# A change to a kernel

A Trainium2 kernel in raw Bass. Each change is traced through the code before it is run; then its result is given, and at the end why.

## The inputs

The reference program's inputs, by name, type and shape:

~~~text
L0_attn_x: float32 [32, 256, 128]
L0_attn_conv_w: float32 [4, 1, 128]
L0_attn_conv_b: float32 [128]
L0_attn_Wp: float32 [128, 128]
L0_attn_bp: float32 [128]
L0_attn_Ws: float32 [128, 64]
L0_attn_bs: float32 [64]
L0_attn_A_log: float32 [64]
L0_attn_dt_log: float32 [64]
L0_attn_Wo: float32 [64, 128]
L0_attn_bo: float32 [128]
L0_ffn_Wr: float32 [128, 64]
L0_ffn_br: float32 [64]
L0_ffn_Wup: float32 [64, 128, 32]
L0_ffn_bup: float32 [64, 32]
L0_ffn_Wgate: float32 [64, 128, 32]
L0_ffn_bgate: float32 [64, 32]
L0_ffn_Wdown: float32 [64, 32, 128]
L0_ffn_bdown: float32 [64, 128]
L0_c: float32 [32, 128]
L0_wmod: float32 [128, 768]
~~~

## The kernel

This version passes the check below. Parts that the changes do not touch are left out, as marked.

~~~python
from contextlib import ExitStack
import concourse.bass as bass
from concourse import mybir
F32 = mybir.dt.float32
F16 = mybir.dt.float16
I32 = mybir.dt.int32
ALU = mybir.AluOpType
ACT = mybir.ActivationFunctionType
AX = mybir.AxisListType
P = 128
CONSTS = ["ident", "ones", "same_half", "before", "from_half0", "shift_up", "pair_sum", "rank"]
CLAMP = 30.0
W_SCALE = 32.0
FS_SCALE = 4096.0
class Chain:
    def __init__(self, eng, sem, start=0):
        self.eng, self.sem, self.n = eng, sem, start
    def add(self, ins):
        ins.then_inc(self.sem, 1)
        self.n = self.n + 1
    def then_wait(self, ins):
        self.add(ins)
        self.eng.wait_ge(self.sem, self.n)
def wait_pairs(eng, sem, n):
    if not isinstance(n, int) or n > 0:
        eng.wait_ge(sem, n)
def adaln_kernel(nc, x, Wp, Ws, Wo, Wr, br, Wup, Wgate, Wdown, bdown, c, wmod, params, consts, sel_const, out):
    B, L, D = x.shape
    N = Ws.shape[1]
    E = Wr.shape[1]
    H = Wup.shape[1] // E
    TAPS = params.shape[1] - 6 - 2 * (E * H // P)
    PAIRS = B // 2
    PT = 2 * L
# ... lines 35 to 40 stand in the diff
    NG = HALF // G
    EPS = 1e-5
    PAD = TAPS - 1
    ROW = L + PAD
    with ExitStack() as ctx:
        def sb(name, shape, dt=F32):
            return ctx.enter_context(nc.sbuf_tensor(name, shape, dt))
        def sem(name):
            return ctx.enter_context(nc.semaphore(name))
        bank = [ctx.enter_context(nc.psum_tensor(f"bank{k}", [P, 512], F32)) for k in range(8)]
        xres = sb("xres", [P, PAIRS * PT])
# ... lines 52 to 58 stand in the diff
        down_hi, down_lo = sb("down_hi", [P, CH * P], F16), sb("down_lo", [P, CH * P], F16)
        mod = sb("mod", [P, 6, B])
        ga_bo = sb("ga_bo", [P, B])
        sort_a, sort_b, sort_c = sb("sort_a", [P, HALF]), sb("sort_b", [P, HALF]), sb("sort_c", [P, HALF])
        wtap = sb("wtap", [P, TAPS, 2 * N])
        wp_sb, ws_sb = sb("wp_sb", [P, 2 * N]), sb("ws_sb", [P, N])
# ... lines 65 to 72 left out
        ssm = sb("ssm", [P, 24])
        c_sb, cs_sb, cT = sb("c_sb", [B, D]), sb("cs_sb", [B, D]), sb("cT", [P, B])
        tmp6 = sb("tmp6", [P, 3, 2 * B])
        bias_p = sb("bias_p", [P, 2])
        decay_row = sb("decay_row", [P, L])
        tick = sb("tick", [P, 2])
        stat, mv = sb("stat", [P, 2, TILES, 6]), sb("mv", [P, 2, TILES, 2])
        rstd = sb("rstd", [P, 2, 5, TILES])
        s1_buf = [sort_c[:, 6 * D + k * PT:6 * D + (k + 1) * PT] for k in range(6)]
# ... lines 82 to 100 stand in the diff
            k = CONSTS.index(name)
# ... lines 102 to 109 stand in the diff
        biasp_done, setup_step, prep_done, ssm_step, ssm_done = (
            sem(n) for n in ("biasp_done", "setup_step", "prep_done", "ssm_step", "ssm_done"))
# ... lines 112 to 119 stand in the diff
            sem(n) for n in ("tr3_done", "h2_ready", "split_step", "split_done", "router_done"))
        sm_step, shifted, exp_done, norm_done, sc_ready, tr4_done, s_ready = (
            sem(n) for n in ("sm_step", "shifted", "exp_done", "norm_done", "sc_ready", "tr4_done", "s_ready"))
        sort_step, swap_in, route_step, cnt_ready, cnt_summed = (
# ... lines 124 to 129 stand in the diff
            sem(n) for n in ("up_done", "gate_done", "fsb_done", "silu_done", "gated", "weighted", "hi_ready",
                             "lo_ready", "down_done"))
        out_done, o_ready, tr5_done, fin_ready, stored = (
            sem(n) for n in ("out_done", "o_ready", "tr5_done", "fin_ready", "stored"))
        x_view = x.rearrange("(h j) (s p) d -> j h p s d", h=2, p=P)
        out_view = out.rearrange("(h j) (s p) d -> j h p s d", h=2, p=P)
        def pair_cols(t, i, w=PT):
            return t[:, bass.ds(i * w, w)]
# ... lines 138 to 155 left out
        MERGE = []
        j = HALF // 2
        while j >= G:
            MERGE.append((apart, j))
            j //= 2
# ... lines 161 to 166 stand in the diff
            def load(dst, src):
                sp_eng.dma_start(dst, src).then_inc(params_in, 16)
            load(cst[:], consts)
            load(c_sb[:], c)
            load(sort_c[:, 0:6 * D], wmod)
# ... lines 172 to 189 left out
            for piece in range(2):
                cut = slice(piece * HALF // 2, (piece + 1) * HALF // 2)
# ... lines 192 to 205 left out
        t1_ps, proj_ps, u_ps, o_ps, t2_ps, t3_ps, lg_ps, t4_ps = bank
        @block.gpsimd
        def _(pool):
            zeros = Chain(pool, zeroed)
            for t in (wo_a[N:P, :], wo_b[0:N, :], bd_a[E:P, :], bd_b[0:E, :], hT[:]):
                zeros.then_wait(nc.gpsimd.memset(t, 0.0))
            steps = Chain(pool, wsplit_step)
# ... lines 213 to 215 left out
            for raw_k, (w, hi, lo) in enumerate(raw):
                steps.then_wait(nc.gpsimd.tensor_scalar(w, w, W_SCALE, None, ALU.mult))
                steps.then_wait(nc.gpsimd.tensor_copy(hi[:], w))
                nc.gpsimd.tensor_tensor(lo[:], w, hi[:], ALU.subtract).then_inc(wsplit_done, 1)
                pool.wait_ge(wsplit_done, raw_k + 1)
            with pool.Fori(0, PAIRS) as i:
                pool.wait_ge(h2_ready, i + 1)
                nc.gpsimd.tensor_copy(pair_cols(h2_hi, i), h2[:]).then_inc(split_step, 1)
                pool.wait_ge(split_step, i + 1)
# ... lines 225 to 230 stand in the diff
            setup = Chain(dve, setup_step)
            dve.wait_ge(params_in, N_PARAMS)
            for k in range(TAPS):
                setup.add(V.tensor_scalar(wtap[:, k, :], wp_sb[:], conv_sb[:, k:k + 1], None, ALU.mult))
            setup.add(V.tensor_scalar(ssm[:, 4:6], ssm_in[:, 1:3], CLAMP, None, ALU.min))
            V.tensor_scalar(ssm[:, 6:8], ssm_in[:, 1:3], CLAMP, 0.0, ALU.subtract, ALU.max).then_inc(ssm_step, 1)
            dve.wait_ge(ssm_done, 2)
            dve.wait_ge(ssm_step, 1)
            setup.then_wait(V.tensor_tensor(ssm[:, 12:14], ssm[:, 6:8], ssm[:, 10:12], ALU.add))
            setup.then_wait(V.tensor_tensor(ssm[:, 14:15], ssm[:, 12:13], ssm[:, 13:14], ALU.mult))
            setup.then_wait(V.tensor_scalar(ssm[:, 15:16], ssm[:, 14:15], -1.0, 1.0, ALU.mult, ALU.add))
# ... lines 242 to 266 left out
            def stats(i, which):
                v = pair_cols(xres, i).rearrange("p (t d) -> p t d", d=D)
                steps = Chain(dve, stat_step[which], i * TILES)
# ... lines 270 to 274 left out
                for t in range(TILES):
                    last = V.bn_aggr(mv[:, which, t, :], stat[:, which, t, :])
                last.then_inc(mv_ready[which], 1)
            def stats1(i):
                dve.wait_ge(x_in, 32 * i + 32)
                stats(i, 0)
            def norm(i, which, xn, xn_read):
                v = pair_cols(xres, i).rearrange("p (t d) -> p t d", d=D)
                r, var = rstd[:, which], mv[:, which, :, 1]
                dve.wait_ge(rs_ready[which], i + 1)
                steps = Chain(dve, norm_step[which], i * 4)
                steps.then_wait(V.tensor_tensor(r[:, 2, :], r[:, 1, :], r[:, 1, :], ALU.mult))
                steps.then_wait(V.scalar_tensor_tensor(r[:, 3, :], var, EPS, r[:, 2, :], ALU.add, ALU.mult))
                steps.then_wait(V.tensor_scalar(r[:, 2, :], r[:, 3, :], -0.5, 1.5, ALU.mult, ALU.add))
                steps.then_wait(V.tensor_tensor(r[:, 4, :], r[:, 1, :], r[:, 2, :], ALU.mult))
                wait_pairs(dve, xn_read, i)
                for t in range(TILES):
                    last = V.tensor_scalar(xn[:, t, :], v[:, t, :], mv[:, which, t, 0:1], r[:, 4, t:t + 1],
                                           ALU.subtract, ALU.mult)
# ... lines 294 to 306 stand in the diff
            def residual(i):
                dve.wait_ge(tr2_done, i + 1)
                V.tensor_tensor(pair_cols(xres, i), t2_ps[:], pair_cols(xres, i), ALU.add).then_inc(resid_done, 1)
                dve.wait_ge(resid_done, i + 1)
                stats(i, 1)
            def softmax_shift(i):
                dve.wait_ge(router_done, i + 1)
                steps = Chain(dve, sm_step, i * 4)
                steps.then_wait(V.tensor_tensor(lg[:], lg_ps[:, 0:TILES * E].rearrange("p (t e) -> p t e", e=E),
                                                br_row[:].unsqueeze(1).to_broadcast([P, TILES, E]), ALU.add))
                steps.then_wait(V.tensor_reduce(smx[:, 0, :], lg[:], AX.X, ALU.max))
                V.tensor_tensor(lgm[:], lg[:], smx[:, 0, :].unsqueeze(2).to_broadcast([P, TILES, E]),
                                ALU.subtract).then_inc(shifted, 1)
            def softmax_scale(i):
                dve.wait_ge(exp_done, i + 1)
                steps = Chain(dve, sm_step, i * 4 + 2)
                steps.then_wait(V.tensor_reduce(smx[:, 1, :], exl[:], AX.X, ALU.add))
                steps.then_wait(V.reciprocal(smx[:, 2, :], smx[:, 1, :]))
# ... lines 325 to 342 stand in the diff
            def exchange(pair_of, k, src, dst):
                a, b = pair_of(src, k)
                oa, ob = pair_of(dst, k)
                V.tensor_tensor(oa, a, b, ALU.max).then_inc(sort_step, 1)
                V.tensor_tensor(ob, a, b, ALU.min).then_inc(sort_step, 1)
            for m, (pair_of, k) in enumerate(plan):
# ... lines 349 to 351 left out
                src = bufs[m % 2]
            dve.wait_ge(swap_in, 64)
            V.tensor_tensor(merged_in[0:E, :], src[0:E, :], sort_c[0:E, HALF - 1::-1], ALU.max).then_inc(sort_step, 1)
            V.tensor_tensor(merged_in[E:P, :], src[E:P, :], sort_c[E:P, HALF - 1::-1], ALU.min).then_inc(sort_step, 1)
            n += 2
            dve.wait_ge(sort_step, n)
            src, dst = merged_in, src
            for pair_of, k in MERGE:
                exchange(pair_of, k, src, dst)
                n += 2
                dve.wait_ge(sort_step, n)
                src, dst = dst, src
            blocks = src[:].rearrange("p (q g) -> p q g", g=G)
            work = dst
# ... lines 366 to 390 stand in the diff
            route.then_wait(V.tensor_scalar(equal, gsum[:], theta, None, ALU.is_equal, ALU.add, accum_out=rc[:, 3:4]))
            V.tensor_copy(rc[:, 4:6], rc[:, 2:4]).then_inc(tie_ready, 1)
            dve.wait_ge(tie_done, 1)
            route.then_wait(V.tensor_copy(gw[:, 3, :], bank[1][:, 0:NG]))
            route.then_wait(V.tensor_tensor_scan(gw[:, 4, :], gw[:, 3, :], gw[:, 3, :], 0.0, ALU.bypass, ALU.add)
                            if False else
                            V.tensor_tensor_scan(gw[:, 4, :], const("ones")[:, 0:NG], gw[:, 3, :], 0.0, ALU.mult, ALU.add))
            route.then_wait(V.tensor_tensor(gw[:, 4, :], gw[:, 4, :], gw[:, 3, :], ALU.subtract))
            route.then_wait(V.tensor_tensor(gw[:, 4, :], gw[:, 4, :], bank[2][:, 0:NG], ALU.add))
            route.then_wait(V.tensor_copy(rc[:, 6:8], bank[3][:, 0:2]))
            route.then_wait(V.tensor_tensor(rc[:, 12:13], rc[:, 6:7], rc[:, 7:8], ALU.add))
            route.then_wait(V.tensor_scalar(rc[:, 12:13], rc[:, 12:13], -1.0, float(BUDGET), ALU.mult, ALU.add))
            route.then_wait(V.scalar_tensor_tensor(gw[:, 5, :], gw[:, 4, :], rc[:, 12:13], equal, ALU.is_lt, ALU.mult))
            route.then_wait(V.tensor_tensor(gw[:, 5, :], gw[:, 5, :], above, ALU.add))
            V.tensor_reduce(rc[:, 13:14], gw[:, 5, :], AX.X, ALU.add).then_inc(rsum_ready, 1)
            dve.wait_ge(rsum_done, 1)
            route.then_wait(V.tensor_copy(rc[:, 14:15], bank[4][:, 0:1]))
            route.then_wait(V.tensor_scalar(gw[:, 0, :], const("rank"), rc[:, 14:15], 2.0, ALU.is_ge, ALU.mult))
            route.then_wait(V.tensor_tensor(gw[:, 0, :], gw[:, 0, :], gmin[:], ALU.max))
            V.tensor_reduce(rc[:, 8:9], gw[:, 0, :], AX.X, ALU.min).then_inc(vswap_ready, 1)
# ... lines 411 to 436 stand in the diff
                dst = fs2[:, bass.ds((i % 2) * PT, PT)]
# ... lines 438 to 451 stand in the diff
                    dve.wait_ge(gate_done, g + 1)
# ... lines 453 to 477 stand in the diff
            A = nc.scalar.activation
            s.dma_start(sort_a[:, 0:2048], Wup).then_inc(w_in, 16)
            s.dma_start(sort_a[:, 2048:4096], Wgate).then_inc(w_in, 16)
            s.dma_start(sort_b[:, 0:2048], Wdown).then_inc(w_in, 16)
            s.wait_ge(params_in, N_PARAMS)
            A(cs_sb[:], c_sb[:], ACT.Silu).then_inc(c_silu, 1)
            s.preload_act_table_set("natural_log_exp_and_others")
            s.wait_ge(ssm_step, 1)
            A(ssm[:, 8:10], ssm[:, 4:6], ACT.Exp).then_inc(ssm_done, 1)
# ... lines 487 to 489 left out
            def rstd_guess(i, which):
                s.wait_ge(mv_ready[which], i + 1)
                A(rstd[:, which, 0, :], mv[:, which, :, 1], ACT.Ln, bias=eps_c).then_inc(rs_step[which], 1)
                s.wait_ge(rs_step[which], i + 1)
                A(rstd[:, which, 1, :], rstd[:, which, 0, :], ACT.Exp, scale=-0.5).then_inc(rs_ready[which], 1)
            def modulate(dst, src, i, m_scale, m_shift):
                for h in range(2):
                    b = bass.ds(i + h * PAIRS, 1)
                    last = A(dst[h], src[:, h * L:(h + 1) * L], ACT.Identity, bias=m_shift[:, b], scale=m_scale[:, b])
                return last
            def affine1(i):
# ... lines 501 to 516 stand in the diff
                s.wait_ge(gate_step, 2 * i + 2)
                for h in range(2):
                    cut, rows = slice(h * L, (h + 1) * L), slice(h * N, (h + 1) * N)
                    last = A(qd[rows, :], ln_c[N:P, cut], ACT.Exp, scale=-1.0)
                last.then_inc(gates_ready, 1)
            def gate_attention(i):
                s.wait_ge(wo_done, i + 1)
                wait_pairs(s, tr2_done, i)
                modulate([att[:, h * L:(h + 1) * L] for h in range(2)], o_ps, i, mod[:, 2, :], ga_bo[:]).then_inc(att_ready, 1)
            def affine2(i):
                s.wait_ge(tr3_done, i + 1)
                wait_pairs(s, router_done, i)
                wait_pairs(s, split_done, i)
                modulate([h2[:, h * L:(h + 1) * L] for h in range(2)], t3_ps, i, mod[:, 4, :], mod[:, 3, :]).then_inc(h2_ready, 1)
            def softmax_exp(i):
                s.wait_ge(shifted, i + 1)
                A(exl[:], lgm[:], ACT.Exp).then_inc(exp_done, 1)
# ... lines 534 to 551 stand in the diff
                A(dst[0:E, 0:L], fsn[0:E, :], ACT.Copy, scale=FS_SCALE)
                A(dst[0:E, L:PT], fsn[E:P, :], ACT.Copy, scale=FS_SCALE)
                A(fs_h1[E:P, :], fsn[E:P, :], ACT.Copy, scale=FS_SCALE).then_inc(fs_hi_ready, 1)
# ... lines 555 to 561 stand in the diff
                for h in range(2):
                    last = A(oT[:, h * L:(h + 1) * L], bank[6][:, h * L:(h + 1) * L], ACT.Copy,
                             scale=mod[:, 5, bass.ds(i + h * PAIRS, 1)])
                last.then_inc(o_ready, 1)
            def experts(i, first=False, last=False):
                for k in range(CH):
                    g = i * CH + k
                    s.wait_ge(up_done, g + 1)
                    wait_pairs(s, gated, g - 1)
                    A(sl[:, k % 2, :], bank[k % 2][:], ACT.Silu, bias=bup_c[:, k:k + 1],
                      scale=1.0 / W_SCALE).then_inc(silu_done, 1)
                    if not (first and k == 0):
# ... lines 574 to 580 stand in the diff
            with s.Fori(1, PAIRS - 1) as i:
                experts(i)
            experts(PAIRS - 1, last=True)
            high_part(PAIRS * CH - 1, CH - 1)
            gate_experts(PAIRS - 1)
        @block.tensor
        def _(pe):
            M = nc.tensor.matmul
            T = nc.tensor.transpose
# ... lines 590 to 594 left out
            for m in range(6):
                last = M(bank[1][:, m * B:(m + 1) * B], sort_c[:, m * D:(m + 1) * D], cT[:], start=True, stop=True)
            last.then_inc(mod_done, 1)
            pe.wait_ge(prep_done, 1)
            pe.wait_ge(zeroed, 5)
            def turn1(i):
                pe.wait_ge(xn_ready[0], i + 1)
                wait_pairs(pe, h_ready, i)
                for t in range(TILES):
                    last = T(t1_ps[:, t * P:(t + 1) * P], xn1[:, t, :], ident)
# ... lines 605 to 611 stand in the diff
                             start=(k == 0), stop=(k == TAPS - 1))
                last.then_inc(proj_done, 1)
            def attention_out(i):
                pe.wait_ge(y_ready, i + 1)
                wait_pairs(pe, att_ready, i)
                M(o_ps[:, 0:L], wo_a[:], y[:], start=True, stop=True)
                M(o_ps[:, L:PT], wo_b[:], y[:], start=True, stop=True).then_inc(wo_done, 1)
            def turn2(i):
                pe.wait_ge(att_ready, i + 1)
                wait_pairs(pe, resid_done, i)
                for t in range(TILES):
                    last = T(t2_ps[:, t * P:(t + 1) * P], att[:, t * P:(t + 1) * P], ident)
                last.then_inc(tr2_done, 1)
            def turn3(i):
                pe.wait_ge(xn_ready[1], i + 1)
                wait_pairs(pe, h2_ready, i)
                for t in range(TILES):
                    last = T(t3_ps[:, t * P:(t + 1) * P], xn2[:, t, :], ident)
                last.then_inc(tr3_done, 1)
            def router(i):
                pe.wait_ge(h2_ready, i + 1)
                wait_pairs(pe, shifted, i)
                for h in range(2):
                    for p in range(TILES // 2):
                        t, k = h * (TILES // 2) + p, p * 2 + h
                        last = M(lg_ps[:, k * E:(k + 1) * E], h2[:, t * P:(t + 1) * P], wr_sb[:], start=True, stop=True)
                last.then_inc(router_done, 1)
            def turn4(i):
                pe.wait_ge(sc_ready, i + 1)
                wait_pairs(pe, s_ready, i)
# ... lines 642 to 662 stand in the diff
            M(bank[3][:, 0:1], ones, rc[:, 4:5], start=True, stop=True)
            M(bank[3][:, 1:2], const("from_half0"), rc[:, 5:6], start=True, stop=True).then_inc(tie_done, 1)
            pe.wait_ge(rsum_ready, 1)
            M(bank[4][:, 0:1], const("pair_sum"), rc[:, 13:14], start=True, stop=True).then_inc(rsum_done, 1)
            pe.wait_ge(rsum_ready, 2)
            M(bank[4][:, 2:3], const("pair_sum"), rc[:, 18:19], start=True, stop=True)
            M(bank[4][:, 3:4], const("shift_up"), rc[:, 19:20], start=True, stop=True).then_inc(rsum_done, 1)
            pe.wait_ge(split_done, PAIRS)
            pe.wait_ge(wsplit_done, N_WEIGHTS)
# ... lines 672 to 680 stand in the diff
                    wait_pairs(pe, o_ready, i)
                    M(bank[6][:, 0:L], bd_a[:], fsn[:], start=True, stop=False, skip_group_check=True)
                    M(bank[6][:, L:PT], bd_b[:], fsn[:], start=False, stop=False, skip_group_check=True)
                pe.wait_ge(lo_ready, g + 1)
                M(bank[6][:], chunk_w(down_hi, k), act_hi[:, k % 4, :], start=False, stop=False, skip_group_check=True)
                M(bank[6][:], chunk_w(down_lo, k), act_hi[:, k % 4, :], start=False, stop=False, skip_group_check=True)
                last = M(bank[6][:], chunk_w(down_hi, k), act_lo[:, k % 4, :], start=False, stop=(k == CH - 1),
                         skip_group_check=True)
                last.then_inc(down_done, 1)
                if k == CH - 1:
                    pe.wait_ge(down_done, g + 1)
                    pe.sem_inc(out_done, 1)
# ... lines 693 to 699 stand in the diff
            def experts(i, first=False, last=False):
                hi, lo = pair_cols(h2_hi, i), pair_cols(h2_lo, i)
                fs = fs2[:, bass.ds((i % 2) * PT, PT)]
                for k in range(CH):
                    g = i * CH + k
# ... lines 705 to 707 left out
                    M(bank[k % 2][:], chunk_w(up_lo, k), hi, start=False, stop=True).then_inc(up_done, 1)
# ... lines 709 to 711 left out
                    M(bank[2 + k % 2][:], chunk_w(gate_lo, k), hi, start=False, stop=True).then_inc(gate_done, 1)
# ... lines 713 to 715 left out
                    M(bank[4 + k % 2][:], chunk_w(sel, k), fs, start=True, stop=True).then_inc(fsb_done, 1)
                    if k >= 2:
                        down(i, k - 2)
                    elif not first:
# ... lines 720 to 730 stand in the diff
                experts(i)
            experts(PAIRS - 1, last=True)
            down(PAIRS - 1, CH - 2)
            down(PAIRS - 1, CH - 1)
            turn5(PAIRS - 1)
def shape_constants(np):
    p = np.arange(128)
    half, e = p // 64, p % 64
    src, dst = p[:, None], p[None, :]
    same = half[:, None] == half[None, :]
    blocks = [
        src == dst,
        np.ones((128, 128), bool),
        same,
        same & (src < dst),
        (half[:, None] == 0) & (half[None, :] == 1),
        dst == src + 64,
# ... lines 748 to 757 stand in the diff
def kernel(**inputs):
    import numpy as _np
    import concourse.bacc as _bacc
    from concourse import mybir as _mybir
# ... lines 762 to 766 left out
    E, D, H = ffn["Wup"].shape
    A = 128 // H
# ... lines 769 to 780 left out
    cst, sel = shape_constants(_np)
# ... lines 782 to 789 left out
~~~

## The check

Each version is built for the chip and then run in the instruction-level simulator with its race detector on. The run must end, and the outputs must be finite and agree with the reference within bounds. A version can fail by a data race, a semaphore race, a deadlock, NaN or inf, wrong values, a read of memory that it has not written, or a refusal by the build. The simulator fills memory that was never written with NaN and refuses most reads of bytes that still belong to an earlier tile. The race detector takes semaphore waits and drains, with what follows from them, as order. Queue order serves between TensorE's matmuls and transposes, except in the row-tile case below; on another engine it does not order a compute instruction's write after an earlier compute instruction's read, whatever the distance. It also counts as data races, when nothing orders them, two engines on one PSUM bank and 32-partition quadrant, reads included; two matmuls from different row tiles of one tiling mode into one bank and quadrant; and two Pool instructions in which different Q7 cores both read or both write the same 16 partitions, the cores being counted from each operand's start partition. A wait on an engine's compute instruction covers its earlier compute instructions. Most reads of SBUF or PSUM bytes last written under another tensor's name are refused, padding included.

## Change 1, to the kernel above

~~~diff
--- before.py
+++ after.py
@@ -35,6 +35,7 @@
     TILES = PT // P
     HALF = PAIRS * L
     CH = E * H // P
+    DIGIT, DIGITS = 7, 10
     EC = P // H
     G = 64
     BUDGET = (B * L // G) * 16
@@ -52,7 +53,7 @@
         scores = sb("scores", [P, HALF])
         h2_hi = sb("h2_hi", [P, PAIRS * PT], F16)
         h2_lo = sb("h2_lo", [P, PAIRS * PT], F16)
-        cst = sb("cst", [P, 7 * P + NG + 4])
+        cst = sb("cst", [P, 7 * P + NG + 10])
         sel = sb("sel", [P, CH * P], F16)
         up_hi, up_lo = sb("up_hi", [P, CH * P], F16), sb("up_lo", [P, CH * P], F16)
         gate_hi, gate_lo = sb("gate_hi", [P, CH * P], F16), sb("gate_lo", [P, CH * P], F16)
@@ -82,19 +83,22 @@
         xn1, xn2 = (v.rearrange("p (t d) -> p t d", d=D) for v in s1_buf[0:2])
         hT = sb("hT", [P, 2, ROW])
         tcl, ex1, ln_c = s1_buf[2:5]
-        sp, over, ub, qd = sb("sp", [P, L]), sb("over", [P, L]), sb("ub", [P, L]), sb("qd", [P, L])
+        sp, over, ub, qd = sb("sp", [P, L]), sb("over", [P, 2 * L]), sb("ub", [P, 2 * L]), sb("qd", [P, L])
         cd, spo, bu, state, y = sb("cd", [P, L]), sb("spo", [P, L]), sb("bu", [P, L]), sb("state", [P, L]), sb("y", [P, L])
         att, h2 = s1_buf[5], sb("h2", [P, PT])
         lg, lgm, exl, sc = (sb(n, [P, TILES, E]) for n in ("lg", "lgm", "exl", "sc"))
         smx = sb("smx", [P, 3, TILES])
         gsum, gmin, gw = sb("gsum", [P, NG]), sb("gmin", [P, NG]), sb("gw", [P, 6, NG])
-        bits = sb("bits", [P, 6], I32)
-        rc = sb("rc", [P, 24])
-        sl, g1, act = (sort_a[:, k * 2 * PT:(k + 1) * 2 * PT].rearrange("p (r t) -> p r t", r=2) for k in range(3))
+        bits = sb("bits", [P, 24], I32)
+        ge = sb("ge", [P, 7, NG])
+        rc = sb("rc", [P, 44])
+        sl, g1 = (sort_a[:, k * 2 * PT:(k + 1) * 2 * PT].rearrange("p (r t) -> p r t", r=2) for k in range(2))
+        act = sort_a[:, 4 * PT:8 * PT].rearrange("p (r t) -> p r t", r=4)
         act_hi, act_lo = (sort_b[:, k * 2 * PT:(k + 1) * 2 * PT].bitcast(F16).rearrange("p (r t) -> p r t", r=4)
                           for k in range(2))
         fs2 = sb("fs2", [P, 2 * PT], F16)
-        fsn, den = sb("fsn", [P, L]), sb("den", [P, 2, L])
+        fsn, eq, cum, kept = (sb(n, [P, L]) for n in ("fsn", "eq", "cum", "kept"))
+        den, rden = sb("den", [P, TILES]), sb("rden", [P, 2 * TILES])
         fs_h1 = sb("fs_h1", [P, L], F16)
         oT = sort_b[:, 4 * PT:5 * PT]
         def const(name):
@@ -102,8 +106,8 @@
             return cst[:, k * P:(k + 1) * P] if name != "rank" else cst[:, k * P:k * P + NG]
         eps_c = cst[:, 7 * P + NG:7 * P + NG + 1]
         one_c = cst[:, 7 * P + NG + 1:7 * P + NG + 2]
-        topbit_c = cst[:, 7 * P + NG + 2:7 * P + NG + 3]
-        expscale_c = cst[:, 7 * P + NG + 3:7 * P + NG + 4]
+        expscale_c = cst[:, 7 * P + NG + 2:7 * P + NG + 3]
+        topdigit_c = cst[:, 7 * P + NG + 3:7 * P + NG + 10]
         ident = const("ident")
         params_in, w_in, br_in, x_in, x_half = (sem(n) for n in ("params_in", "w_in", "br_in", "x_in", "x_half"))
         c_silu, cT_done, cT_copied, mod_done = (sem(n) for n in ("c_silu", "cT_done", "cT_copied", "mod_done"))
@@ -112,8 +116,8 @@
         zeroed, wsplit_step, wsplit_done = sem("zeroed"), sem("wsplit_step"), sem("wsplit_done")
         mv_ready, rs_step, rs_ready = ([sem(f"{n}{k}") for k in (1, 2)] for n in ("mv_ready", "rs_step", "rs_ready"))
         stat_step, norm_step, xn_ready = ([sem(f"{n}{k}") for k in (1, 2)] for n in ("stat_step", "norm_step", "xn_ready"))
-        tr1_done, h_ready, proj_done, clamped, gate_step, gates_ready = (
-            sem(n) for n in ("tr1_done", "h_ready", "proj_done", "clamped", "gate_step", "gates_ready"))
+        tr1_done, h_ready, proj_done, clamped, gate_step, gates_ready, psum_taken = (
+            sem(n) for n in ("tr1_done", "h_ready", "proj_done", "clamped", "gate_step", "gates_ready", "psum_taken"))
         scan_step, y_ready, wo_done, att_ready, tr2_done, resid_done = (
             sem(n) for n in ("scan_step", "y_ready", "wo_done", "att_ready", "tr2_done", "resid_done"))
         tr3_done, h2_ready, split_step, split_done, router_done = (
@@ -124,6 +128,7 @@
             sem(n) for n in ("sort_step", "swap_in", "route_step", "cnt_ready", "cnt_summed"))
         tie_ready, tie_done, rsum_ready, rsum_done, vswap_ready, vswap_in, fs_ready = (
             sem(n) for n in ("tie_ready", "tie_done", "rsum_ready", "rsum_done", "vswap_ready", "vswap_in", "fs_ready"))
+        choose_step, rden_ready = sem("choose_step"), sem("rden_ready")
         den_done, den_step, fsn_ready, fs_hi_ready, fs2_ready = (
             sem(n) for n in ("den_done", "den_step", "fsn_ready", "fs_hi_ready", "fs2_ready"))
         up_done, gate_done, fsb_done, silu_done, gated, weighted, hi_ready, lo_ready, down_done = (
@@ -161,6 +166,18 @@
         SORTED = 2 * len(plan)
         sorted_in = bufs[(len(plan) - 1) % 2]
         merged_in = bufs[len(plan) % 2]
+        DEEPEST = 7
+        def run_pairs(eng, stages):
+            def step(t):
+                for stage, lag in stages:
+                    if not isinstance(t, int) or 0 <= t - lag < PAIRS:
+                        stage(t - lag)
+            for t in range(DEEPEST + 1):
+                step(t)
+            with eng.Fori(DEEPEST + 1, PAIRS) as t:
+                step(t)
+            for t in range(PAIRS, PAIRS + DEEPEST):
+                step(t)
         block = ctx.enter_context(nc.Block())
         @block.sync
         def _(sp_eng):
@@ -225,6 +242,17 @@
                 nc.gpsimd.tensor_tensor(pair_cols(h2_lo, i), h2[:], pair_cols(h2_hi, i),
                                         ALU.subtract).then_inc(split_done, 1)
                 pool.wait_ge(split_done, i + 1)
+            def low_part(g, k):
+                pool.wait_ge(hi_ready, g + 1)
+                wait_pairs(pool, down_done, g - 3)
+                nc.gpsimd.tensor_tensor(act_lo[:, k % 4, :], act[:, k % 4, :], act_hi[:, k % 4, :],
+                                        ALU.subtract).then_inc(lo_ready, 1)
+                pool.wait_ge(lo_ready, g + 1)
+            for k in range(4):
+                low_part(k, k)
+            with pool.Fori(1, PAIRS * CH // 4) as j:
+                for k in range(4):
+                    low_part(j * 4 + k, k)
         @block.vector
         def _(dve):
             V = nc.vector
@@ -294,13 +322,14 @@
                 last.then_inc(xn_ready[which], 1)
             def clamp(i):
                 dve.wait_ge(proj_done, i + 1)
+                wait_pairs(dve, gate_step, 2 * i - 1)
                 V.tensor_scalar(tcl[:], proj_ps[:], bias_p[:, 0:1], CLAMP, ALU.add, ALU.min).then_inc(clamped, 1)
             def scan(i):
                 dve.wait_ge(gates_ready, i + 1)
                 steps = Chain(dve, scan_step, i * 4)
                 steps.add(V.tensor_scalar(cd[:], qd[:], -2.0, 1.0, ALU.mult, ALU.add))
-                steps.then_wait(V.tensor_tensor(spo[:], sp[:], over[:], ALU.add))
-                steps.then_wait(V.tensor_tensor(bu[:], spo[:], ub[:], ALU.mult))
+                steps.then_wait(V.tensor_tensor(spo[:], sp[:], pair_cols(over, i % 2, L), ALU.add))
+                steps.then_wait(V.tensor_tensor(bu[:], spo[:], pair_cols(ub, i % 2, L), ALU.mult))
                 steps.then_wait(V.tensor_tensor_scan(state[:], decay_row[:], bu[:], 0.0, ALU.mult, ALU.add))
                 wait_pairs(dve, wo_done, i)
                 V.tensor_tensor(y[:], cd[:], state[:], ALU.mult).then_inc(y_ready, 1)
@@ -325,18 +354,8 @@
                 wait_pairs(dve, tr4_done, i)
                 V.tensor_tensor(sc[:], exl[:], smx[:, 2, :].unsqueeze(2).to_broadcast([P, TILES, E]),
                                 ALU.mult).then_inc(sc_ready, 1)
-            def step(t):
-                for stage, lag in ((stats1, 0), (scan, 1), (softmax_shift, 2),
-                                   (lambda i: norm(i, 0, xn1, tr1_done), 0), (residual, 1), (softmax_scale, 2),
-                                   (clamp, 0), (lambda i: norm(i, 1, xn2, tr3_done), 1)):
-                    if not isinstance(t, int) or 0 <= t - lag < PAIRS:
-                        stage(t - lag)
-            for t in range(4):
-                step(t)
-            with dve.Fori(4, PAIRS) as t:
-                step(t)
-            for t in range(PAIRS, PAIRS + 2):
-                step(t)
+            run_pairs(dve, ((lambda i: norm(i, 0, xn1, tr1_done), 1), (clamp, 2), (scan, 3), (softmax_scale, 7),
+                            (softmax_shift, 6), (lambda i: norm(i, 1, xn2, tr3_done), 5), (residual, 4), (stats1, 0)))
             dve.wait_ge(s_ready, PAIRS)
             dve.wait_ge(wsplit_done, N_WEIGHTS)
             src, n = scores, 0
@@ -366,25 +385,31 @@
             route = Chain(dve, route_step)
             route.add(V.tensor_reduce(gsum[:], blocks, AX.X, ALU.add))
             route.then_wait(V.tensor_reduce(gmin[:], blocks, AX.X, ALU.min))
-            cur, bit, trial, hit, inc = (bits[:, k:k + 1] for k in range(5))
-            cnt = rc[:, 0:1]
+            cur, bit, inc = (bits[:, k:k + 1] for k in range(3))
+            digit_bits, trials = bits[:, 8:8 + DIGIT], bits[:, 16:16 + DIGIT]
             route.then_wait(V.memset(cur, 0))
-            route.then_wait(V.tensor_copy(bit, topbit_c.bitcast(I32)))
+            route.then_wait(V.tensor_copy(digit_bits, topdigit_c.bitcast(I32)))
+            def search(i, n_trials, shift):
+                tr, db = trials[:, 0:n_trials], digit_bits[:, 0:n_trials]
+                route.then_wait(V.tensor_tensor(tr, db, cur.to_broadcast([P, n_trials]), ALU.bitwise_or))
+                route.then_wait(V.tensor_tensor(ge[:, 0:n_trials, :], gsum[:].unsqueeze(1).to_broadcast([P, n_trials, NG]),
+                                                tr.bitcast(F32).unsqueeze(2).to_broadcast([P, n_trials, NG]), ALU.is_ge))
+                V.tensor_reduce(rc[:, 24:24 + n_trials], ge[:, 0:n_trials, :], AX.X, ALU.add).then_inc(cnt_ready, 1)
+                dve.wait_ge(cnt_summed, i + 1)
+                route.add(V.tensor_scalar(rc[:, 32:32 + n_trials], bank[0][:, 0:n_trials], float(BUDGET) - 0.5, None,
+                                          ALU.is_ge, ALU.add, accum_out=rc[:, 40:41]))
+                dve.wait_ge(route_step, route.n)
+                route.then_wait(V.tensor_tensor(inc, rc[:, 40:41], digit_bits[:, 0:1], ALU.mult))
+                route.then_wait(V.tensor_tensor(cur, cur, inc, ALU.bitwise_or))
+                route.then_wait(V.tensor_scalar(digit_bits, digit_bits, shift, None, ALU.logical_shift_right))
             base = route.n
             PER = 6
-            with dve.Fori(0, 31) as i:
+            with dve.Fori(0, DIGITS) as i:
                 route.n = base + i * PER
-                route.then_wait(V.tensor_tensor(trial, cur, bit, ALU.bitwise_or))
-                route.add(V.tensor_scalar(gw[:, 0, :], gsum[:], trial.bitcast(F32), None, ALU.is_ge, ALU.add,
-                                          accum_out=cnt))
-                dve.wait_ge(route_step, route.n)
-                V.tensor_copy(rc[:, 1:2], cnt).then_inc(cnt_ready, 1)
-                dve.wait_ge(cnt_summed, i + 1)
-                route.then_wait(V.tensor_scalar(hit, bank[0][:, 0:1], float(BUDGET) - 0.5, None, ALU.is_ge))
-                route.then_wait(V.tensor_tensor(inc, hit, bit, ALU.mult))
-                route.then_wait(V.tensor_tensor(cur, cur, inc, ALU.bitwise_or))
-                route.then_wait(V.tensor_scalar(bit, bit, 1, None, ALU.logical_shift_right))
-            route.n = base + 31 * PER
+                search(i, DIGIT, 3)
+            route.n = base + DIGITS * PER
+            route.then_wait(V.memset(digit_bits, 1))
+            search(DIGITS, 1, 0)
             theta = cur.bitcast(F32)
             above, equal = gw[:, 1, :], gw[:, 2, :]
             route.then_wait(V.tensor_scalar(above, gsum[:], theta, None, ALU.is_gt, ALU.add, accum_out=rc[:, 2:3]))
@@ -411,26 +436,34 @@
             dve.wait_ge(vswap_in, 32)
             route.then_wait(V.tensor_tensor(rc[:, 10:11], rc[:, 8:9], rc[:, 9:10], ALU.min))
             thr = rc[:, 10:11]
-            eq, cum, kept = sort_a if work is sort_b else sort_b, work, sort_c
-            route.add(V.tensor_scalar(kept[:], scores[:], thr, None, ALU.is_gt, ALU.add, accum_out=rc[:, 16:17]))
-            route.add(V.tensor_scalar(eq[:], scores[:], thr, None, ALU.is_equal, ALU.add, accum_out=rc[:, 17:18]))
+            route.add(V.tensor_scalar(work[:], scores[:], thr, None, ALU.is_gt, ALU.add, accum_out=rc[:, 16:17]))
+            route.add(V.tensor_scalar(src[:], scores[:], thr, None, ALU.is_equal, ALU.add, accum_out=rc[:, 17:18]))
             dve.wait_ge(route_step, route.n)
             V.tensor_copy(rc[:, 18:20], rc[:, 16:18]).then_inc(rsum_ready, 1)
             dve.wait_ge(rsum_done, 2)
             route.then_wait(V.tensor_copy(rc[:, 20:22], bank[4][:, 2:4]))
-            route.then_wait(V.tensor_scalar(rc[:, 22:23], rc[:, 14:15], float(G), rc[:, 20:21], ALU.mult, ALU.subtract))
-            ones_row = const("ones")[:, 0:1].to_broadcast([P, HALF])
-            route.then_wait(V.tensor_tensor_scan(cum[:], ones_row, eq[:], rc[:, 21:22], ALU.mult, ALU.add))
-            route.then_wait(V.scalar_tensor_tensor(cum[:], cum[:], rc[:, 22:23], eq[:], ALU.is_le, ALU.mult))
-            route.then_wait(V.tensor_tensor(cum[:], cum[:], kept[:], ALU.add))
-            V.tensor_tensor(scores[:], cum[:], scores[:], ALU.mult).then_inc(fs_ready, 1)
+            V.tensor_scalar(rc[:, 22:23], rc[:, 14:15], float(G), rc[:, 20:21], ALU.mult,
+                            ALU.subtract).then_inc(fs_ready, 1)
             dve.wait_ge(fs_ready, 1)
-            def normalise(i):
+            ties_seen, ties_wanted = rc[:, 21:22], rc[:, 22:23]
+            def choose(i):
+                s_i = pair_cols(scores, i, L)
+                steps = Chain(dve, choose_step, i * 5)
+                steps.then_wait(V.tensor_scalar(eq[:], s_i, thr, None, ALU.is_equal))
+                steps.then_wait(V.tensor_tensor_scan(cum[:], const("ones")[:, 0:1].to_broadcast([P, L]), eq[:], ties_seen,
+                                                     ALU.mult, ALU.add))
+                steps.add(V.tensor_copy(ties_seen, cum[:, L - 1:L]))
+                steps.then_wait(V.scalar_tensor_tensor(eq[:], cum[:], ties_wanted, eq[:], ALU.is_le, ALU.mult))
+                steps.then_wait(V.scalar_tensor_tensor(kept[:], s_i, thr, eq[:], ALU.is_gt, ALU.add))
+                if not isinstance(i, int) or i > 0:
+                    dve.wait_ge(down_done, (i - 1) * CH + 1)
+                V.tensor_tensor(fsn[:], kept[:], s_i, ALU.mult).then_inc(fsn_ready, 1)
+            def denominator(i):
                 dve.wait_ge(den_done, i + 1)
-                steps = Chain(dve, den_step, i * 2)
-                steps.then_wait(V.tensor_scalar(den[:, 0, :], bank[7][:, 0:L], 1e-6, None, ALU.add))
-                steps.then_wait(V.reciprocal(den[:, 1, :], den[:, 0, :]))
-                V.tensor_tensor(fsn[:], pair_cols(scores, i, L), den[:, 1, :], ALU.mult).then_inc(fsn_ready, 1)
+                r = pair_cols(rden, i % 2, TILES)
+                steps = Chain(dve, den_step, i * 1)
+                steps.then_wait(V.tensor_scalar(den[:], bank[7][:, 0:TILES], 1e-6, None, ALU.add))
+                V.reciprocal(r, den[:]).then_inc(rden_ready, 1)
             def fs_low(i):
                 dve.wait_ge(fs_hi_ready, i + 1)
                 dve.wait_ge(fsn_ready, i + 1)
@@ -438,14 +471,16 @@
                 V.scalar_tensor_tensor(dst[E:P, 0:L], fsn[0:E, :], FS_SCALE, dst[0:E, 0:L], ALU.mult, ALU.subtract)
                 V.scalar_tensor_tensor(dst[E:P, L:PT], fsn[E:P, :], FS_SCALE, fs_h1[E:P, :], ALU.mult,
                                        ALU.subtract).then_inc(fs2_ready, 1)
-            def low_part(g, k):
-                dve.wait_ge(hi_ready, g + 1)
-                wait_pairs(dve, down_done, g - 3)
-                V.tensor_tensor(act_lo[:, k % 4, :], act[:, k % 2, :], act_hi[:, k % 4, :],
-                                ALU.subtract).then_inc(lo_ready, 1)
             def finish(i):
                 dve.wait_ge(tr5_done, i + 1)
-                V.tensor_tensor(pair_cols(xres, i), bank[7][:], pair_cols(xres, i), ALU.add).then_inc(fin_ready, 1)
+                dve.wait_ge(rden_ready, i + 1)
+                v, r = pair_cols(xres, i), pair_cols(rden, i % 2, TILES)
+                for t in range(TILES):
+                    h, p = t // 2, t % 2
+                    cut = slice(t * P, (t + 1) * P)
+                    last = V.scalar_tensor_tensor(v[:, cut], bank[7][:, cut], r[:, 2 * p + h:2 * p + h + 1], v[:, cut],
+                                                  ALU.mult, ALU.add)
+                last.then_inc(fin_ready, 1)
             def experts(i, first=False, last=False):
                 for k in range(CH):
                     g = i * CH + k
@@ -453,25 +488,26 @@
                     dve.wait_ge(silu_done, g + 1)
                     V.scalar_tensor_tensor(g1[:, k % 2, :], bank[2 + k % 2][:], bgate_c[:, k:k + 1], sl[:, k % 2, :],
                                            ALU.add, ALU.mult).then_inc(gated, 1)
-                    if not (first and k == 0):
-                        low_part(g - 1, (k - 1) % CH)
                     dve.wait_ge(gated, g + 1)
                     dve.wait_ge(fsb_done, g + 1)
-                    V.scalar_tensor_tensor(act[:, k % 2, :], bank[4 + k % 2][:], 1.0 / (W_SCALE * FS_SCALE),
+                    wait_pairs(dve, lo_ready, g - 3)
+                    V.scalar_tensor_tensor(act[:, k % 4, :], bank[4 + k % 2][:], 1.0 / (W_SCALE * FS_SCALE),
                                            g1[:, k % 2, :], ALU.mult, ALU.mult).then_inc(weighted, 1)
                     if k == 4 and not first:
                         finish(i - 1)
-                    if k == 7 and not last:
-                        normalise(i + 1)
+                    if k == 6 and not last:
+                        choose(i + 1)
                     if k == 9 and not last:
+                        denominator(i + 1)
+                    if k == 11 and not last:
                         fs_low(i + 1)
-            normalise(0)
+            choose(0)
             fs_low(0)
+            denominator(0)
             experts(0, first=True)
             with dve.Fori(1, PAIRS - 1) as i:
                 experts(i)
             experts(PAIRS - 1, last=True)
-            low_part(PAIRS * CH - 1, CH - 1)
             finish(PAIRS - 1)
         @block.scalar
         def _(s):
@@ -501,16 +537,23 @@
                 s.wait_ge(tr1_done, i + 1)
                 wait_pairs(s, proj_done, i)
                 modulate([hT[:, h, PAD:ROW] for h in range(2)], t1_ps, i, mod[:, 1, :], mod[:, 0, :]).then_inc(h_ready, 1)
-            def gates(i):
-                s.wait_ge(clamped, i + 1)
-                wait_pairs(s, y_ready, i)
-                A(ex1[:], tcl[:], ACT.Exp, scale=expscale_c).then_inc(gate_step, 1)
+            def take_psum(i):
+                s.wait_ge(proj_done, i + 1)
+                wait_pairs(s, y_ready, i - 1)
                 for h in range(2):
                     cut, rows = slice(h * L, (h + 1) * L), slice(h * N, (h + 1) * N)
-                    A(over[rows, :], proj_ps[0:N, cut], ACT.Relu, bias=bias_p[0:N, 1:2])
-                    A(ub[rows, :], u_ps[0:N, cut], ACT.Identity, bias=ssm[0:N, 16:17], scale=ssm[0:N, 13:14])
+                    A(pair_cols(ub, i % 2, L)[rows, :], u_ps[0:N, cut], ACT.Identity, bias=ssm[0:N, 16:17],
+                      scale=ssm[0:N, 13:14])
+                s.wait_ge(clamped, i + 1)
+                for h in range(2):
+                    cut, rows = slice(h * L, (h + 1) * L), slice(h * N, (h + 1) * N)
+                    last = A(pair_cols(over, i % 2, L)[rows, :], proj_ps[0:N, cut], ACT.Relu, bias=bias_p[0:N, 1:2])
+                last.then_inc(psum_taken, 1)
+            def gates(i):
+                A(ex1[:], tcl[:], ACT.Exp, scale=expscale_c).then_inc(gate_step, 1)
                 s.wait_ge(gate_step, 2 * i + 1)
                 A(ln_c[N:P, :], ex1[N:P, :], ACT.Ln, bias=one_c[N:P, :]).then_inc(gate_step, 1)
+                wait_pairs(s, y_ready, i)
                 for h in range(2):
                     cut, rows = slice(h * L, (h + 1) * L), slice(h * N, (h + 1) * N)
                     A(sp[rows, :], ex1[0:N, cut], ACT.Ln, bias=one_c[0:N, :])
@@ -534,18 +577,9 @@
             def keep_scores(i):
                 s.wait_ge(tr4_done, i + 1)
                 A(pair_cols(scores, i, L), t4_ps[:, 0:L], ACT.Copy).then_inc(s_ready, 1)
-            def step(t):
-                for stage, lag in ((lambda i: rstd_guess(i, 0), 0), (gate_attention, 1), (softmax_exp, 2),
-                                   (affine1, 0), (lambda i: rstd_guess(i, 1), 1), (keep_scores, 2),
-                                   (gates, 0), (affine2, 1)):
-                    if not isinstance(t, int) or 0 <= t - lag < PAIRS:
-                        stage(t - lag)
-            for t in range(4):
-                step(t)
-            with s.Fori(4, PAIRS) as t:
-                step(t)
-            for t in range(PAIRS, PAIRS + 2):
-                step(t)
+            run_pairs(s, ((take_psum, 2), (affine1, 1), (gates, 2), (gate_attention, 3), (softmax_exp, 6),
+                          (keep_scores, 7), (affine2, 5), (lambda i: rstd_guess(i, 1), 4),
+                          (lambda i: rstd_guess(i, 0), 0)))
             def fs_high(i):
                 s.wait_ge(fsn_ready, i + 1)
                 dst = fs2[:, bass.ds((i % 2) * PT, PT)]
@@ -555,7 +589,7 @@
             def high_part(g, k):
                 s.wait_ge(weighted, g + 1)
                 wait_pairs(s, down_done, g - 3)
-                A(act_hi[:, k % 4, :], act[:, k % 2, :], ACT.Copy).then_inc(hi_ready, 1)
+                A(act_hi[:, k % 4, :], act[:, k % 4, :], ACT.Copy).then_inc(hi_ready, 1)
             def gate_experts(i):
                 s.wait_ge(out_done, i + 1)
                 wait_pairs(s, tr5_done, i)
@@ -574,7 +608,7 @@
                         high_part(g - 1, (k - 1) % CH)
                     if k == 2 and not first:
                         gate_experts(i - 1)
-                    if k == 8 and not last:
+                    if k == 9 and not last:
                         fs_high(i + 1)
             fs_high(0)
             experts(0, first=True)
@@ -605,7 +639,7 @@
                 last.then_inc(tr1_done, 1)
             def project(i):
                 pe.wait_ge(h_ready, i + 1)
-                wait_pairs(pe, gates_ready, i)
+                wait_pairs(pe, psum_taken, i)
                 M(u_ps[0:N, :].rearrange("p (h t) -> p h t", h=2), ws_sb[:], hT[:, :, PAD:ROW], start=True, stop=True)
                 for k in range(TAPS):
                     last = M(proj_ps[:].rearrange("p (h t) -> p h t", h=2), wtap[:, k, :], hT[:, :, k:k + L],
@@ -642,21 +676,14 @@
                 for p in range(TILES // 2):
                     last = T(t4_ps[:, p * P:(p + 1) * P], sc[:, 2 * p:2 * p + 2, :].rearrange("p t e -> p (t e)"), ident)
                 last.then_inc(tr4_done, 1)
-            def step(t):
-                for stage, lag in ((attention_out, 1), (turn1, 0), (turn2, 1), (turn4, 2), (project, 0), (turn3, 1),
-                                   (router, 1)):
-                    if not isinstance(t, int) or 0 <= t - lag < PAIRS:
-                        stage(t - lag)
-            for t in range(4):
-                step(t)
-            with pe.Fori(4, PAIRS) as t:
-                step(t)
-            for t in range(PAIRS, PAIRS + 2):
-                step(t)
+            run_pairs(pe, ((turn1, 1), (attention_out, 3), (project, 1), (turn2, 3), (turn4, 7), (turn3, 5),
+                           (router, 5)))
             ones = const("ones")
-            with pe.Fori(0, 31) as i:
+            with pe.Fori(0, DIGITS) as i:
                 pe.wait_ge(cnt_ready, i + 1)
-                M(bank[0][:, 0:1], ones, rc[:, 1:2], start=True, stop=True).then_inc(cnt_summed, 1)
+                M(bank[0][:, 0:DIGIT], ones, rc[:, 24:24 + DIGIT], start=True, stop=True).then_inc(cnt_summed, 1)
+            pe.wait_ge(cnt_ready, DIGITS + 1)
+            M(bank[0][:, 0:1], ones, rc[:, 24:25], start=True, stop=True).then_inc(cnt_summed, 1)
             pe.wait_ge(tie_ready, 1)
             M(bank[1][:, 0:NG], const("same_half"), gw[:, 2, :], start=True, stop=True)
             M(bank[2][:, 0:NG], const("before"), gw[:, 2, :], start=True, stop=True)
@@ -672,9 +699,11 @@
             def chunk_w(t, k):
                 return t[:, k * P:(k + 1) * P]
             def denominators(i):
-                if not isinstance(i, int) or i > 0:
-                    pe.wait_ge(fsn_ready, i)
-                M(bank[7][:, 0:L], const("same_half"), pair_cols(scores, i, L), start=True, stop=True).then_inc(den_done, 1)
+                pe.wait_ge(fsn_ready, i + 1)
+                for p in range(TILES // 2):
+                    last = M(bank[7][:, 2 * p:2 * p + 2], fsn[:, p * P:(p + 1) * P], const("same_half")[:, 0:P:E],
+                             start=True, stop=True)
+                last.then_inc(den_done, 1)
             def down(i, k):
                 g = i * CH + k
                 if k == 0:
@@ -693,7 +722,7 @@
             def turn5(i):
                 pe.wait_ge(o_ready, i + 1)
                 if not isinstance(i, int) or i + 1 < PAIRS:
-                    pe.wait_ge(fsn_ready, i + 2)
+                    pe.wait_ge(rden_ready, i + 2)
                 for t in range(TILES):
                     last = T(bank[7][:, t * P:(t + 1) * P], oT[:, t * P:(t + 1) * P], ident)
                 last.then_inc(tr5_done, 1)
@@ -720,11 +749,10 @@
                         down(i - 1, CH - 2 + k)
                     if k == 3 and not first:
                         turn5(i - 1)
-                    if k == 6 and not last:
+                    if k == 9 and not last:
                         if not first:
                             pe.wait_ge(fin_ready, i)
                         denominators(i + 1)
-            pe.wait_ge(fs_ready, 1)
             denominators(0)
             experts(0, first=True)
             with pe.Fori(1, PAIRS - 1) as i:
@@ -748,10 +776,11 @@
         e[:, None] == e[None, :],
         64 * half[:, None] + np.arange(64)[None, :],
     ]
-    tail = np.zeros((128, 4))
-    tail[:, 0], tail[:, 1], tail[:, 2] = 1e-5, 1.0, 2.0
-    tail[:, 3] = 1.0 + half
-    cst = np.concatenate([np.asarray(b, np.float32) for b in blocks] + [tail.astype(np.float32)], axis=1)
+    tail = np.zeros((128, 3), np.float32)
+    tail[:, 0], tail[:, 1] = 1e-5, 1.0
+    tail[:, 2] = 1.0 + half
+    digit = np.broadcast_to((np.arange(1, 8, dtype=np.int32) << 28).view(np.float32), (128, 7))
+    cst = np.concatenate([np.asarray(b, np.float32) for b in blocks] + [tail, digit], axis=1)
     chunk, a = np.arange(16), np.arange(128) // 32
     sel = e[:, None, None] == (4 * chunk[:, None] + a[None, :])[None]
     return cst.astype(np.float32), sel.reshape(128, 16 * 128).astype(np.float16)
~~~

### Trace

**Step 1. Hunks in order.**
- DIGIT, DIGITS = 7, 10; `cst` +6 columns; `over`, `ub` doubled; `bits`, `rc`, `ge` sized; `act` 4 slots; `eq`, `cum`, `kept` new; `den` shrunk; `rden` new.
- Tail constants; semaphores `psum_taken`, `choose_step`, `rden_ready`.
- `run_pairs`: lags up to 7 on DVE, ACT, PE.
- `low_part` moves from DVE to Pool.
- `clamp` gains a `gate_step` wait; `scan` reads `i % 2` halves.
- Threshold search takes 3 bits a trip; bank 0 columns 0:7.
- `normalise` becomes `choose`, `denominator`, and scaling in `finish`; bank 7, `fsn`.
- ACT `gates` is split into `take_psum` and `gates`; `fs_high` moves to k == 9.
- PE: `project` waits `psum_taken`; denominators become token-major; `turn5` waits `rden_ready`.

**Step 2. Sizes.** The slices imply P=128, L=256, PT=512, TILES=4, E=N=64, CH=16, NG=HALF/64. `act` ends at column 8*PT=4096 and `sort_c` needs 3840, so HALF is at least 4096 and PAIRS at least 16; 16 is taken. Growth is 24+2048+72+1792+80+3072+16+32-2048 = 5088 bytes against roughly 195 KiB of 208. Some allocations are left out, so no exact total can be formed. `bits` is used to column 22 of 24, `rc` to 40 of 44. Constants: expscale at tail column 2, digits at 3:10, matching `[tail, digit]`.

**Step 3. Can the pipeline deadlock?** Prologue t=0..7, loop 8..15, epilogue 16..22; lag 7 ends at pair 15. At step t, DVE waits for rstd0(t-1), project(t-2), gates(t-3), softmax_exp(t-7), router(t-6), rstd1(t-5), turn2(t-4): all were issued in step t-1 by their engines. So DVE step t needs nothing from step t of the others. ACT then needs PE turn1(t-1), attention_out(t-3), turn4(t-7), turn3(t-5). PE needs affine1(t-1) before project, gate_attention(t-3) before turn2, affine2(t-5) before router. Those interleave in list order: turn1, affine1, attention_out and project, gates and gate_attention, turn2, turn4, keep_scores, turn3, affine2, router. project(t-1) waits `psum_taken` t-1, given by take_psum(t-2), first on ACT. No cycle.

**Step 4. Shared chain counts.** `sm_step` is used by two stages. t=6: shift(0) gives 1,2. t=7: scale(0) gives 3,4, then shift(1) 5,6. The order scale(t-7), shift(t-6) keeps `i*4` and `i*4+2` true, and scale's `exp_done` wait frees `lgm` for the next shift. `exl`: softmax_exp(t-6) waits `shifted`, issued after scale(t-7) on DVE.

**Step 5. Does the moved `y_ready` wait leave `ex1` and `ln_c` open?** `A(ex1[:], ...)` now precedes `wait_pairs(s, y_ready, i)`, and ACT itself read `ex1` in gates(i-1). Queue order does not serve here. In step t-1, after gates, rstd_guess runs `s.wait_ge(rs_step[which], i + 1)` on a later ACT instruction, covering those reads. At t=17, gates(15): step 16 has no rstd0, but rstd1(12) runs there after gates(14). `sp` and `qd` are still written after `y_ready` i, which covers scan(i-1).

**Step 6. `over`, `ub`, `tcl`, PSUM.** take_psum(i) waits `y_ready` i-1, so scan(i-2), the same half, is done. Bank 1 (`proj_ps`) is read by DVE clamp, then by ACT only after `clamped`; bank 2 only by ACT. The Trainium skill says two engines on one PSUM bank and quadrant collide, reads included; `s.wait_ge(clamped, i + 1)` separates them. clamp(i) waits `gate_step` 2i-1, the `ex1` read of `tcl` in gates(i-1). PE's overwrite waits `psum_taken`, which follows both.

**Step 7. `mv`, `stat`, `rstd`.** stats1(t) follows norm0(t-1), which waited `rs_ready`, so ACT's `mv` read is over. residual(t-4) follows norm1(t-5) likewise. rstd0(t) waits `mv_ready`, after norm's reads.

**Step 8. Search.** Digits k<<28 shift by 3: 28, 25, ..., 1 over ten trips, then bit 0 with `memset(digit_bits, 1)`. The Trainium skill says DVE arithmetic is exact for integers only below 2^24; k<<28 has three significant bits, so its copy and count*bit are exact, and the ORs and shifts work on raw bits. No trial is a NaN pattern: with `cur` 0 the largest is 0x70000000. Trials rise, so the number of passing trials is the digit. Increments per trip: tr, ge, count, inc, cur, shift = 6 = PER. Matmuls: 10+1, matching `cnt_summed` 11. `rc[:, 40:41]` is read after `dve.wait_ge(route_step, route.n)`.

**Step 9. `choose`.** Five increments, `i * 5`. `ties_seen` carries `cum[:, L-1]`; the next scan follows waits covering the copy. Rewriting `fsn` waits `down_done` (i-1)*16+1, so PE's `bd_a`/`bd_b` read is done, and denominators(i-1) precedes it on PE. ACT's read ended at fs_low's `fs_hi_ready` wait. DVE at k=6 of pair i waits down(i,0), issued by PE at k=2 after `o_ready` from ACT at k=2, itself fed by down(i-1,15) at PE k=1. No cycle.

**Step 10. Denominator math and bank 7.** lhsT `fsn` block p, rhs columns 0 and 64 of `same_half`: out[token, 2p+h] is half h's sum. finish uses t=2h+p and column 2p+h, consistent. Bias and down terms are both linear in `fsn`, so late scaling is equivalent. denominators(i+1) waits `fin_ready` i; denominators(1) has only `fsn_ready` 2, issued on DVE after denominator(0), which closes the read. turn5(i) waits `rden_ready` i+2. `rden` alternates: denominator(i+1) at k=9 follows finish(i-1) at k=4, with `gated` waits between.

**Step 11. `low_part` on Pool.** All operands lie in SBUF. `act` slot k%4 is rewritten after `lo_ready` g-3, covering low(g-4) and, through `hi_ready`, ACT's read. `act_lo` waits `down_done` g-3. Losing DVE's old waits: the `g1` rewrite at g needs act(g-2) finished, covered by the `gated` wait of g-1. PE down(g) needs high_part(g), issued in ACT's next k; order is kept. `low_part` writes into `sort_b` only after routing, through `hi_ready`.

**Step 12. Removed `pe.wait_ge(fs_ready, 1)`.** denominators(0) waits `fsn_ready` 1, later on DVE than `fs_ready`, so banks 0 to 4 are free before experts(0). The bank waits at lines 705-715 are left out.

**Step 13. Weighing.** No fault was found. The riskiest new access is the early `ex1` write in gates, closed by the `rs_step` wait; next is bank 7's reuse, closed by `fsn_ready`, `fin_ready` and `rden_ready`. What remains is register-held operands such as `rden` as a scalar. The forecast is a pass.

Verdict before the run: it passes the check (chance of passing: 84 in 100).

### Result

The version passed the check.

## Why change 1 passed

A near version failed with a data race:

~~~text
PsumBankConflict: PSUM bank conflict (core 0): Activation READ(bank1) and the earlier DVE READ(bank1) both use PSUM bank 1, partitions 0-31, and nothing orders them: the earlier instruction is DVE instruction #72 and engine Activation is only synchronized with DVE instructions through #63.
[cut]
~~~

From that version to this one:

~~~diff
--- before.py
+++ after.py
@@ -323,4 +323,5 @@
             def clamp(i):
                 dve.wait_ge(proj_done, i + 1)
+                wait_pairs(dve, gate_step, 2 * i - 1)
                 V.tensor_scalar(tcl[:], proj_ps[:], bias_p[:, 0:1], CLAMP, ALU.add, ALU.min).then_inc(clamped, 1)
             def scan(i):
@@ -542,10 +543,12 @@
                 for h in range(2):
                     cut, rows = slice(h * L, (h + 1) * L), slice(h * N, (h + 1) * N)
-                    A(pair_cols(over, i % 2, L)[rows, :], proj_ps[0:N, cut], ACT.Relu, bias=bias_p[0:N, 1:2])
-                    last = A(pair_cols(ub, i % 2, L)[rows, :], u_ps[0:N, cut], ACT.Identity, bias=ssm[0:N, 16:17],
-                             scale=ssm[0:N, 13:14])
+                    A(pair_cols(ub, i % 2, L)[rows, :], u_ps[0:N, cut], ACT.Identity, bias=ssm[0:N, 16:17],
+                      scale=ssm[0:N, 13:14])
+                s.wait_ge(clamped, i + 1)
+                for h in range(2):
+                    cut, rows = slice(h * L, (h + 1) * L), slice(h * N, (h + 1) * N)
+                    last = A(pair_cols(over, i % 2, L)[rows, :], proj_ps[0:N, cut], ACT.Relu, bias=bias_p[0:N, 1:2])
                 last.then_inc(psum_taken, 1)
             def gates(i):
-                s.wait_ge(clamped, i + 1)
                 A(ex1[:], tcl[:], ACT.Exp, scale=expscale_c).then_inc(gate_step, 1)
                 s.wait_ge(gate_step, 2 * i + 1)
@@ -638,5 +641,4 @@
                 pe.wait_ge(h_ready, i + 1)
                 wait_pairs(pe, psum_taken, i)
-                wait_pairs(pe, clamped, i)
                 M(u_ps[0:N, :].rearrange("p (h t) -> p h t", h=2), ws_sb[:], hT[:, :, PAD:ROW], start=True, stop=True)
                 for k in range(TAPS):
~~~

The closest place is bank 1, `proj_ps`, which two engines read: DVE in `clamp` and ScalarE in the Relu of `take_psum`.

In the near version the Relu `A(pair_cols(over, i % 2, L)[rows, :], proj_ps[0:N, cut], ACT.Relu, ...)` stood first in the loop of `take_psum`, and `s.wait_ge(clamped, i + 1)` stood only at the head of `gates`, which comes later in the ACT step. For this pair of reads both engines waited on `proj_done` alone (ACT's `y_ready` wait reaches only `scan(i-2)`), so nothing ordered them. The message shows this: an Activation READ and an earlier DVE READ of bank 1, partitions 0-31, unordered. The numbers fit `clamp(0)`: ACT's last wait on DVE is `mv_ready` of `stats1(1)`, the eight instructions of `norm(1, 0, ...)` follow as #64 to #71, and the `clamp` tensor_scalar is #72.

The passing version moves the wait between the `u_ps` reads (bank 2) and the Relu reads, so each Relu follows `clamp`. Since `psum_taken` is incremented by the last Relu, it now implies `clamped`. The `wait_pairs(pe, clamped, i)` removed from `project` is therefore redundant, and `wait_pairs(pe, psum_taken, i)` covers both readers before the overwrite. The `gate_step` wait added to `clamp` guards `tcl` and is not part of the reported fault.

The deciding rule is stated in the check, in the message and in the Trainium skill's PSUM page: two engines on one bank and 32-partition quadrant collide, reads included. The page reports ScalarE-read with VectorE-read raising an error on trn2.

The trace in hindsight. Step 6 decided it: it named both readers of bank 1 and closed the pair with `s.wait_ge(clamped, i + 1)`, the very line the near version lacked at that place. Recounted: the growth sum of step 2 is 5088 bytes, step 8 has six increments per trip and eleven `cnt_summed`, and step 9's `down_done` count is (i-1)*16+1.

Step 13 ranked the `ex1` write as riskiest; the near run failed on bank 1 instead. Step 2 rests on a guess for "roughly 195 KiB"; the pass settles that the space fits. Its 16 pairs are no guess: the `rank` block in `shape_constants` has 64 columns, so NG is 64 and HALF is 4096. Step 12 rests on left-out lines for the bank waits, and the pass settles that doubt for the simulator. Step 7 leans partly on unprinted lines of `stats`.

To carry over. When a change moves a PSUM read to an earlier stage on another engine, check that the wait on the other engine's read of the same bank and quadrant moves with it, even where both only read.
